# A change to a kernel

A Trainium2 kernel in raw Bass for eight cores. Each change is traced through the code before it is run; then its result is given, and at the end why.

## The inputs

From the reference program:

~~~python
kernel_name = 'mk_adaln_d1_jaxref_r4_1ace7e'
~~~

The reference program's inputs, by name, type and shape, before any split over the cores:

~~~text
L0_attn_hidden_states: float32 [4, 512, 1024]
L0_attn_in_proj_w: float32 [1024, 4096]
L0_attn_conv_w: float32 [2048, 4]
L0_attn_conv_b: float32 [2048]
L0_attn_x_proj_w: float32 [96, 2048]
L0_attn_dt_proj_w: float32 [2048, 64]
L0_attn_dt_bias: float32 [2048]
L0_attn_A_log: float32 [2048, 16]
L0_attn_D_param: float32 [2048]
L0_attn_out_proj_w: float32 [1024, 2048]
L0_attn_dt_ln_w: float32 [64]
L0_attn_B_ln_w: float32 [16]
L0_attn_C_ln_w: float32 [16]
L0_ffn_W_res: float32 [16, 1024]
L0_ffn_W_pre: float32 [4, 1024]
L0_ffn_W_post: float32 [4, 1024]
L0_ffn_H_res_base: float32 [4, 4]
L0_ffn_H_pre_base: float32 [4]
L0_ffn_H_post_base: float32 [4]
L0_ffn_gate: float32 [1]
L0_ffn_W_branch: float32 [256, 256]
L0_c: float32 [4, 1024]
L0_wmod: float32 [1024, 6144]
~~~

## The kernel

This version passes the check below. Parts that the changes do not touch are left out, as marked.

~~~python
from contextlib import ExitStack
import concourse.bass as bass
from concourse import mybir
F32, F32R = mybir.dt.float32, mybir.dt.float32r
ALU = mybir.AluOpType
ACT = mybir.ActivationFunctionType
AX = mybir.AxisListType.X
CORES = 8
P = 128
B, L, H = 4, 512, 1024
DIN, N, K, R = 2048, 16, 4, 64
TM = B * L // CORES
T = 2 * TM
M0 = T - TM
TT, MT = T // P, TM // P
KH, KD = H // P, DIN // P
E = R + 2 * N
S, C = 4, 256
NL = S * S + 2 * S
# ... lines 20 to 39 stand in the diff
OUT_STEP = 2
PASSES = ((0, 0), (0, 1), (1, 0))
ON_PE = 3
BALANCE_ASK = 7
class Steps:
    def __init__(self, eng, sem):
        self.eng, self.sem, self.n = eng, sem, 0
    def mark(self, ins):
        ins.then_inc(self.sem, 1)
        self.n += 1
# ... lines 50 to 78 stand in the diff
        with ExitStack() as first:
            def part(name, shape):
                return first.enter_context(nc.sbuf_tensor(name, shape, F32R))
            hT_parts = [part(f"hT_part{i}", [P, KH, T]) for i in range(2)]
            pairs = [part(f"w_parts{i}", [P, 2, H]) for i in range(HEAD - 1)]
            part("x_proj_place", [P, KD // 2, TM])
# ... lines 85 to 95 stand in the diff
        tmp = sb("tmp", [P, 6, T])
# ... lines 97 to 105 stand in the diff
        dtb = sb("dtb", [P, KD])
        alog = sb("alog", [P, KD, N])
        dsc = sb("dsc", [P, KD])
        dpw = sb("dpw", [R, DIN])
# ... lines 110 to 116 stand in the diff
        wlg = sb("wlg", [P, KH, NL])
# ... lines 118 to 135 stand in the diff
        modw = [dt_sb[:, 4 * r:4 * r + 4].rearrange("p (i a) t -> p i (a t)", i=2) for r in range(4)]
        c_bc, c_th, junk = (tmp[:, 2 * i:2 * i + 2].rearrange("p a t -> p (a t)") for i in range(3))
        signs = [tmp[:, 2 * i:2 * i + 2].rearrange("p a t -> p (a t)") for i in range(2)]
        cacc, cth = [tmp[:, i] for i in range(2)], [tmp[:, 2 + i] for i in range(2)]
        e_, e1_, l_ = ([tmp[:, 2 * k + i] for i in range(2)] for k in range(3))
# ... lines 141 to 150 stand in the diff
            return wring[:, i % WR]
# ... lines 152 to 156 left out
        h2 = dt_sb[:, 4:8].rearrange("p (q a) t -> p q (a t)", q=MT)
# ... lines 158 to 168 stand in the diff
        Pb, Eb = (xc_sb[:, 9, 64 + 16 * i:64 + 16 * i + MT * 2 * S] for i in range(2))
# ... lines 170 to 174 left out
        def slot_in(prefix, ring, i):
            return s[f"{prefix}{i % ring}"], 16 * (i // ring + 1)
        @block.sync
        def _(sp):
# ... lines 179 to 183 left out
            def load_mod_cols(k):
                if k >= 4:
                    sp.wait_ge(s["modc_done"], k - 3)
                sp.dma_start(modw[k % 4], w_mod_cols[k]).then_inc(s[f"modw_in{k % 4}"], 16)
            def used(i):
                if i < W_Z:
                    return s["w_split"], i - W_X + 1
# ... lines 191 to 198 stand in the diff
                    sp.wait_ge(*used(i - WR))
                if i < W_MOD:
                    src = w_in[i].rearrange("p k c -> p (k c)")
                elif i < W_OUT:
                    src = w_mod[(i - W_MOD) // QUARTERS, (i - W_MOD) % QUARTERS]
                else:
                    src = w_out[i - W_OUT]
                sem, _ = slot_in("w_in", WR, i)
# ... lines 207 to 215 stand in the diff
            load_mod_cols(1)
# ... lines 217 to 229 left out
            for dst, src in later:
# ... lines 231 to 238 stand in the diff
            loaded = W_Z + WR
# ... lines 240 to 250 stand in the diff
            sp.dma_start(out[0], x1[:, 0]).then_inc(s["out_st"], 16)
            sp.wait_ge(s["out_ready"], ON_PE)
            sp.dma_start(out[1], x1[:, 1]).then_inc(s["out_st"], 16)
            sp.wait_ge(s["out_st"], 16 * MT)
        @block.tensor
        def _(pe):
# ... lines 257 to 290 left out
            for kt in range(HEAD, KD):
# ... lines 292 to 295 left out
                else:
                    ssm(2 * (kt - HEAD))
# ... lines 298 to 327 stand in the diff
                    pe.wait_ge(s["sum_done"], MT * (N * (g + 1) - 1) + tt + 1)
# ... lines 329 to 364 stand in the diff
                        mm = pe.matmul(ps[2 * tt + half][:], z_sb[:, kt, tt * P:(tt + 1) * P],
                                       wslot(W_OUT + kt)[:, half * 512:(half + 1) * 512], start=(kt == 0), stop=(kt == KD - 1))
                        if kt == KD - 1:
                            mm.then_inc(s["out_mm"], 1)
                if MT - 1 in tiles and kt < KD - 1:
# ... lines 370 to 384 stand in the diff
            for tt in range(MT):
                for kt in range(KD - GK, KD):
                    project_out(kt, [tt])
            for tt in range(MT):
                pe.wait_ge(s["h2_done"], tt + 1)
                for j in range(2):
                    bank = 4 + j
# ... lines 392 to 423 left out
        def _(act):
            own = Steps(act, s["act_own"])
# ... lines 426 to 462 left out
            act.activation(ssq[0:E, :], ps[6][0:E, :], ACT.Square).then_inc(s["ssq_done"], 1)
            act.wait_ge(s["ms_done"], 1)
            own.link(act.activation(ssq[0:E, :], ps[7][0:E, :], ACT.Ln))
            act.activation(ssq[0:E, :], ssq[0:E, :], ACT.Exp, scale=-0.5).then_inc(s["rstd_rms"], 1)
# ... lines 467 to 522 stand in the diff
                own.link(act.activation(sm[:, 1, tt:tt + 1], sm[:, 0, tt:tt + 1], ACT.Ln))
                act.activation(sm[:, 1, tt:tt + 1], sm[:, 1, tt:tt + 1], ACT.Exp, scale=-0.5).then_inc(s["rstd2_ready"], 1)
# ... lines 525 to 527 left out
                act.activation(sq_out, h2[:, tt], ACT.Square, accum_out=Lall[:, tt, NL:NL + 1]).then_inc(s["ssq2_done"], 1)
# ... lines 529 to 565 left out
        def _(pool):
            def split_w(kt):
                pool.wait_ge(s["w_high"], kt + 1)
                pool.tensor_tensor(w_parts(kt)[:, 1], wslot(W_X + kt), w_parts(kt)[:, 0].bitcast(F32), ALU.subtract).then_inc(s["w_split"], 1)
# ... lines 570 to 573 left out
                pool.tensor_tensor(hT_parts[1][:, k, :], hT[:, k, :], hT_parts[0][:, k, :].bitcast(F32), ALU.subtract).then_inc(s["hT_split"], 1)
# ... lines 575 to 578 left out
                    split_w(HEAD)
# ... lines 580 to 596 stand in the diff
            for tt in range(MT):
# ... lines 598 to 602 left out
                pool.tensor_tensor(yp[:, tt], yp[:, tt], rows[:, 3], ALU.mult).then_inc(s["pool_own"], 1)
# ... lines 604 to 606 left out
        def _(dve):
            own = Steps(dve, s["dve_own"])
            def ts(out_, in_, a, b_, op0, op1=None):
                return dve.tensor_scalar(out_, in_, a, b_, op0, op1) if op1 is not None else dve.tensor_scalar(out_, in_, a, None, op0)
            def newton(r, v, t):
                own.link(dve.tensor_tensor(t, r, r, ALU.mult))
                own.link(dve.tensor_tensor(t, t, v, ALU.mult))
# ... lines 614 to 619 stand in the diff
            dve.scalar_tensor_tensor(ccol[:, 1], ccol[:, 1], 1.0, ccol[:, 0], ALU.add, ALU.mult).then_inc(s["silu_c"], 1)
            for tt in range(TT):
                dve.wait_ge(s[f"x_in{tt}"], 16)
                for half in range(2):
                    ins = dve.bn_stats(st[:, tt, half, :], x4[:, tt, 512 * half:512 * half + 512])
# ... lines 625 to 650 left out
                dve.tensor_copy(w_parts(kt)[:, 0], wslot(W_X + kt)).then_inc(s["w_high"], 1)
# ... lines 652 to 655 left out
                dve.tensor_copy(hT_parts[0][:, k, :], hT[:, k, :]).then_inc(s["hT_high"], 1)
# ... lines 657 to 666 left out
            dve.wait_ge(s["conv_in"], 16 * 4)
# ... lines 668 to 674 stand in the diff
            own.link(ts(gcol[:, 3:4], gcol[:, 2:3], -1.0, 1.0, ALU.mult, ALU.add))
# ... lines 676 to 695 left out
            def softplus(kt, part):
                i = kt % 2
                if part == 0:
                    dve.wait_ge(s["l_ready"], kt + 1)
                    own.mark(dve.scalar_tensor_tensor(e1_[i], e1_[i], 1.0, e_[i], ALU.subtract, ALU.subtract))
                elif part == 1:
                    dve.wait_ge(s["dve_own"], own.n)
                    own.mark(dve.tensor_tensor(l_[i], l_[i], e1_[i], ALU.subtract))
# ... lines 704 to 730 stand in the diff
                    ins = dve.scalar_tensor_tensor(ysum(g, tt), ps[4 + tt][:], c, ysum(g, tt), ALU.mult, ALU.add)
                ins.then_inc(s["sum_done"], 1)
            def silu_z(g):
                dve.wait_ge(s["tanh_z"], g + 1)
                dve.scalar_tensor_tensor(zgroup(g), zth[:], 1.0, zgroup(g), ALU.add, ALU.mult).then_inc(s["z_silu"], 1)
# ... lines 736 to 747 left out
            def floor_row(r, sign, part, done):
# ... lines 749 to 753 left out
                dve.wait_ge(s["dve_own"], own.n)
                if part == 1:
                    own.mark(dve.scalar_tensor_tensor(g, g, -1.0, g, ALU.mult, ALU.max))
                elif part == 2:
# ... lines 758 to 778 stand in the diff
                if step:
# ... lines 780 to 783 left out
                scan(GK * step + 3)
# ... lines 785 to 797 stand in the diff
                    floor_row(0, signs[0], n - FLOOR_STEP, "ga_ready")
# ... lines 799 to 913 left out
def kernel(**inputs):
# ... lines 915 to 918 left out
    att = {k[len("L0_attn_"):]: v for k, v in a.items() if k.startswith("L0_attn_")}
# ... lines 920 to 925 stand in the diff
    averages[E] = EPS_RMS
    w_mod = a["L0_wmod"]
    shared = {
# ... lines 929 to 932 left out
        "x_proj": cols(att["x_proj_w"].T, KD),
# ... lines 934 to 939 stand in the diff
        "averages": averages,
# ... lines 941 to 949 left out
    halves = L // TM
    maps = []
    for core in range(CORES):
        b, half = divmod(core, halves)
# ... lines 954 to 960 stand in the diff
        own = {k: np.ascontiguousarray(v) for k, v in own.items()}
# ... lines 962 to 965 left out
    build(nc, out=out, **args)
    r = run(nc, maps, core_ids=list(range(CORES)))
    return np.concatenate([r.results[core]["out_y"].reshape(TM, H) for core in range(CORES)]).reshape(B, L, H)
~~~

## The check

Each version is built for the chip and then run in the instruction-level simulator with its race detector on. The run must end, and the outputs must be finite and agree with the reference within bounds. A version can fail by a data race, a semaphore race, a deadlock, NaN or inf, wrong values, a read of memory that it has not written, or a refusal by the build. The simulator fills memory that was never written with NaN and refuses most reads of bytes that still belong to an earlier tile. The race detector takes semaphore waits and drains, with what follows from them, as order. Queue order serves between TensorE's matmuls and transposes, except in the row-tile case below; on another engine it does not order a compute instruction's write after an earlier compute instruction's read, whatever the distance. It also counts as data races, when nothing orders them, two engines on one PSUM bank and 32-partition quadrant, reads included; two matmuls from different row tiles of one tiling mode into one bank and quadrant; and two Pool instructions in which different Q7 cores both read or both write the same 16 partitions, the cores being counted from each operand's start partition. A wait on an engine's compute instruction covers its earlier compute instructions. Most reads of SBUF or PSUM bytes last written under another tensor's name are refused, padding included.

## Change 1, to the kernel above

~~~diff
--- before.py
+++ after.py
@@ -20,20 +20,24 @@
 ITERS, REFRESH, TAU = 50, 16, 0.1
 EPS_LN, EPS_RMS, EPS_FFN = 1e-5, 1e-6, 1.1920929e-07
 G_MIN = 0.25
-A_LEAST = 1e-24
-RESET = 1e28
+OFF_DIAGONAL = -1e4
 GK = 4
 NG = KD // GK
 STEPS = NG * N
-HR, VR, UR, BR, WR = 6, 4, 8, 4, 5
+QN = 4
+QUADS = NG * N // QN
+UNITS = 4 * QUADS
+KR = P // 2
+HR, VR, UR, BR, WR, ER, AR = 8, 2, 8, 4, 5, 2, 2
 HEAD = 4
 EXTRA = 2
 OTHER_MOD = 8
 QUARTERS = 4
 W_X, W_Z, W_MOD, W_OUT = 0, KD, 2 * KD, 2 * KD + OTHER_MOD * QUARTERS
 W_ALL = W_OUT + KD
-DT_GAP = 3
-DT_LAG = 2
+Z_FIRST = 4
+EARLY_UNITS = 6
+MOD_STEP = 31
 GATE_STEP = 1
 TANH_STEP, SILU_STEP = 12, 15
 FLOOR_STEP = 4
@@ -50,29 +54,54 @@
     def link(self, ins):
         self.mark(ins)
         self.eng.wait_ge(self.sem, self.n)
-def z_units(step):
-    g, n = divmod(step, N)
-    first = 4 if g == 0 else GATE_STEP + 1
-    return [g * KD // 2 + n - first] if g < 2 and first <= n < first + KD // 2 else []
-def mod_units(step):
-    g, n = divmod(step, N)
-    after_z = GATE_STEP + 1 + KD // 2
-    early = N - after_z
-    if g == 1 and n >= after_z:
-        return [n - after_z]
-    i = early + 2 * (n - GATE_STEP - 1)
-    return [i, i + 1] if g == 2 and early <= i < OTHER_MOD * QUARTERS else []
-def dt_units(step):
-    g, n = divmod(step, N)
-    return [GK * (g + 1) + n // DT_GAP] if g + 1 < NG and n % DT_GAP == 0 and n < DT_GAP * GK else []
+def units_by(step):
+    if step < -1:
+        return QN
+    return EARLY_UNITS if step < 0 else min(UNITS, 8 + 56 * step // 47)
+def prefix_units(step):
+    return range(units_by(step - 1), units_by(step))
+def unit_place(k):
+    quad, i = divmod(k, 4)
+    g, q = divmod(quad, N // QN)
+    pair, tt = divmod(i, 2)
+    return quad, g, q, pair, tt
+def full_quads(step):
+    return [k // 4 for k in prefix_units(step) if k % 4 == 3]
+def z_halves(step):
+    halves = []
+    for kt in range(Z_FIRST, KD):
+        first = 1 + 12 * (kt - Z_FIRST) // 5
+        if first <= step <= first + 1:
+            halves.append((kt, step - first))
+    return halves
+def dt_step(kt):
+    c = kt - GK
+    return 2 * c if c < GK else 3 * c - 3
+def dt_units(step, lag=0):
+    return [kt for kt in range(GK, KD) if dt_step(kt) + lag == step]
+def u_units(step):
+    units = []
+    for kt in range(GK, KD):
+        g = kt // GK
+        free = N * (g - 1) + 1 + kt % GK if g >= 2 else 0
+        if max(dt_step(kt) + 3, free) == step:
+            units.append(kt)
+    return units
+def part_units(step):
+    m, odd = divmod(step - MOD_STEP, 2)
+    return [m] if 0 <= m < OTHER_MOD and not odd else []
+def sum_units(step):
+    return part_units(step - 1)
 def out_units(step):
     g, n = divmod(step, N)
     return [n - OUT_STEP] if g == NG - 1 and OUT_STEP <= n < OUT_STEP + KD - GK else []
 def loads_used(step):
-    return W_Z + sum(len(z_units(i)) + len(mod_units(i)) + len(out_units(i)) for i in range(step))
-def build(nc, x, ident, carry, c_row, c_cols, w_in, conv_w, conv_b, x_proj, dt_proj, dt_bias, A_log, D_param,
+    z = sum(half for i in range(step) for _, half in z_halves(i))
+    mod = sum(len(part_units(i)) for i in range(step))
+    return W_Z + Z_FIRST + z + mod * QUARTERS + sum(len(out_units(i)) for i in range(step))
+def build(nc, x, ident, carry, c_row, c_cols, w_in, conv_w, conv_b, x_proj, dt_proj, dt_bias, A_log, A_diag, D_param,
           w_out, ln_w, averages, w_mod_cols, w_mod, W_logits, bases, gate, W_branch, out):
-    b_rows = nc.dram_tensor("b_rows", (N, T), F32).ap()
+    b_rows = nc.dram_tensor("b_rows", (N, TM), F32).ap()
     with ExitStack() as ctx:
         def sb(name, shape):
             return ctx.enter_context(nc.sbuf_tensor(name, shape, F32))
@@ -85,11 +114,13 @@
             pairs.append(part(f"w_parts{HEAD - 1}", [P, 2, H]))
             part("xc_place", [P, HEAD, T])
             pairs += [part(f"w_parts{HEAD + i}", [P, 2, H]) for i in range(EXTRA)]
-        u_sb = sb("u_sb", [P, UR, T])
-        vy = sb("vy", [P, VR + 2 * MT, T])
-        hring = sb("hring", [P, HR, T])
+        u_sb = sb("u_sb", [P, UR, TM])
+        hring = sb("hring", [P, HR, TM])
+        vy = sb("vy", [P, 2 * VR + 2 * MT, T])
         zth = sb("zth", [P, GK, TM])
-        bbc = sb("bbc", [P, BR, T])
+        bbc = sb("bbc", [P, BR, TM])
+        a_diag = sb("a_diag", [P, AR, GK * QN * KR])
+        ering = sb("ering", [P, ER, 2 * QN * P])
         z_sb = sb("z_sb", [P, KD, TM])
         xc_sb = sb("xc_sb", [P, KD, T])
         dt_sb = sb("dt_sb", [P, KD, T])
@@ -97,9 +128,14 @@
         wring = sb("wring", [P, WR, H])
         hT = sb("hT", [P, KH, T])
         idn = sb("idn", [P, P])
-        flags = sb("flags", [P, 2])
+        flags = sb("flags", [P, 1])
+        corner = sb("corner", [P, P])
+        ones = sb("ones", [P, 1])
+        u_pre = sb("u_pre", [P, 2, TM])
+        h0_rows = sb("h0_rows", [P, T])
+        h0 = sb("h0", [P, QUADS, QN, GK])
         ccol = sb("ccol", [P, 2, KH])
-        ccb = sb("ccb", [P, KH, P])
+        ccb = sb("ccb", [P, KH, 32])
         modc = sb("modc", [P, 2, KH])
         cw = sb("cw", [P, KD, K])
         cb = sb("cb", [P, KD])
@@ -110,7 +146,7 @@
         lnw = sb("lnw", [E, 1])
         avg = sb("avg", [E + 1, E])
         nrm = sb("nrm", [E + 1, T])
-        ccm = sb("ccm", [P, MT, 2 * N])
+        ccm = sb("ccm", [P, TT, 2 * N])
         st = sb("st", [P, TT, 2, 6])
         mv = sb("mv", [P, TT, 2])
         sm = sb("sm", [P, 3, TT])
@@ -118,18 +154,21 @@
         base = sb("base", [P, NL])
         gcol = sb("gcol", [P, 4])
         wbr = sb("wbr", [P, C // P, C])
-        ps = [ctx.enter_context(nc.psum_tensor(f"bank{i}", [P, T], F32)) for i in range(6)]
+        x_pair = ctx.enter_context(nc.psum_tensor("x_pair", [P, 2, T], F32))
+        ps = [x_pair[:, i] for i in range(2)]
+        ps += [ctx.enter_context(nc.psum_tensor(f"bank{i}", [P, T], F32)) for i in range(2, 6)]
         pair = ctx.enter_context(nc.psum_tensor("bank_pair", [P, 2, T], F32))
         ps += [pair[:, i] for i in range(2)]
         c_ps = pair[:].rearrange("p a t -> p (a t)")
         names = """early_in conv_in later_in x_in0 x_in1 x_in2 x_in3 modw_in0 modw_in1 modw_in2 modw_in3 w_in0 w_in1 w_in2
-            w_in3 w_in4 mod_part out_used tanh_c silu_c rates gate_exp var_ready rstd_ready xn_done xn_turned hT_done modc_done
+            w_in3 w_in4 out_used tanh_c silu_c rates gate_exp var_ready rstd_ready xn_done xn_turned hT_done modc_done
             tail_cut x_proj_done tap_done conv_done tanh_done xc_done ssm_done ssq_done ms_done rstd_rms nrm_done
-            b_st c_turned c_done dt_mm l_ready dt_done u_done dt_ready b_in0 b_in1 b_in2 b_in3 da_ready v_ready
+            b_st c_turned c_done dt_mm l_ready dt_done u_done b_in0 b_in1 b_in2 b_in3 da_ready v_ready
             scan_done h_turned sum_done z_mm z_ev mod_mm mod_ev conv_w_ready tanh_z z_silu y_turned gate_read gate_done out_mm
             xres_in ga_ready gb_ready var2_ready rstd2_ready h2_done ssq2_done h2_turned h2_ev logit_mm logit_ev ask answer
             pre_diag pre_turned pre_ev branch_mm y_scaled x1_done mix_diag mix_mm out_ready out_st ccb_done
-            act_own pool_own dve_own w_high w_split hT_high hT_split""".split()
+            act_own pool_own dve_own a_in0 a_in1 a_ready s_done upre_done u_turned ut_ready dt_read x_mm parts_ready sum_mm
+            e_ready w_ready c_mm c_ev h0_mm h0_ready corner_done w_high w_split hT_high hT_split""".split()
         s = {n: ctx.enter_context(nc.semaphore(n)) for n in names}
         x4 = vy[:].rearrange("p (q a) t -> p q (a t)", q=TT)
         xn = xc_sb[:, KD // 2:KD].rearrange("p (q a) t -> p q (a t)", q=TT)
@@ -141,10 +180,18 @@
         rows = hT[:].rearrange("p (r a) t -> p r (a t)", r=4)
         xpw = z_sb[:, 0:KD * E // TM].rearrange("p a t -> p (a t)").rearrange("p (k e) -> p k e", e=E)
         ssq = tmp[0:E + 1, 4]
-        def vslot(i):
-            return vy[:, i % VR]
+        def vslot(step):
+            return vy[:, 2 * (step % VR):2 * (step % VR) + 2].rearrange("p a (b t) -> p (a b) t", t=TM)
         def ysum(g, tt):
-            return vy[:, VR + (g % 2) * MT + tt]
+            return vy[:, 2 * VR + (g % 2) * MT + tt]
+        def suffix(kt):
+            return xc_sb[:, kt, 0:M0]
+        def u_turned(kt):
+            return dt_sb[:, kt, 0:M0]
+        def rates_of(quad):
+            return a_diag[:, quad % AR].rearrange("p (j n c) -> p j n c", j=GK, n=QN)
+        def weighted(k):
+            return ering[:, k % ER].rearrange("p (j n d) -> p j n d", j=2, n=QN)
         def zgroup(g):
             return z_sb[:, GK * g:GK * g + GK]
         def wslot(i):
@@ -158,11 +205,12 @@
         h2T = dt_sb[:, 8:12].rearrange("p a (b t) -> p (a b) t", t=TM)
         prod = dt_sb[:, 12:14]
         preT = dt_sb[:, 12].rearrange("p (q c) -> p q c", q=MT)
-        sq_out = hring[:, 0:2].rearrange("p a t -> p (a t)")
-        yp = hring[:, 2:6].rearrange("p (q a) t -> p q (a t)", q=MT)
+        sq_out = hring[:, 0:4].rearrange("p a t -> p (a t)")
+        yp = ering
+        mod_parts = tmp[:, 0]
         gated = [t.rearrange("p (i a) t -> p i (a t)", i=S) for t in (vy[:, 0:8], xc_sb[:, 0:8])]
         diag = tmp[:].rearrange("p a (b c) -> p (a b) c", c=P)
-        xres = u_sb[:, 0:4].rearrange("p (q a) t -> p q (a t)", q=MT)
+        xres = a_diag
         Tb = xc_sb[:, 8, 0:MT * S * S]
         Kb, Zb = (ps[6 + i][:, 0:MT * S * S] for i in range(2))
         Ub, Vb, Mb, Sb_, ub, vb, lnu, lnv = (xc_sb[:, 9, 8 * i:8 * i + MT * S] for i in range(8))
@@ -191,8 +239,7 @@
                 if i < W_MOD:
                     return s["z_mm"], i - W_Z + 1
                 if i < W_OUT:
-                    m, q = divmod(i - W_MOD, QUARTERS)
-                    return (s["mod_mm"], m + 1) if q == QUARTERS - 1 else (s["mod_part"], m * (QUARTERS - 1) + q + 1)
+                    return s["mod_mm"], (i - W_MOD) // QUARTERS + 1
                 return s["out_used"], i - W_OUT + 1
             def load_w(i):
                 if i >= WR:
@@ -207,9 +254,14 @@
                 sp.dma_start(wslot(i), src).then_inc(sem, 16)
             def load_b(step):
                 if step >= BR:
-                    sp.wait_ge(s["v_ready"], GK * (step - BR + 1))
+                    sp.wait_ge(s["v_ready"], step - BR + 1)
                 sem, _ = slot_in("b_in", BR, step)
                 sp.dma_start(bbc[:, step % BR], b_rows[step % N].partition_broadcast(P)).then_inc(sem, 16)
+            def load_rates(quad):
+                if quad >= AR:
+                    sp.wait_ge(s["e_ready"], 4 * (quad - AR + 1))
+                sem, _ = slot_in("a_in", AR, quad)
+                sp.dma_start(a_diag[:, quad % AR], A_diag[quad]).then_inc(sem, 16)
             load_mod_cols(0)
             load_w(0)
             load_w(1)
@@ -231,8 +283,11 @@
                 sp.dma_start(dst, src).then_inc(s["later_in"], 16)
             for i in range(HEAD + 1, W_Z + WR):
                 load_w(i)
+            sp.wait_ge(s["x_proj_done"], KD)
+            for quad in range(AR):
+                load_rates(quad)
             sp.wait_ge(s["nrm_done"], 1)
-            sp.dma_start(b_rows, nrm[R:R + N, :]).then_inc(s["b_st"], 16)
+            sp.dma_start(b_rows, nrm[R:R + N, M0:T]).then_inc(s["b_st"], 16)
             sp.wait_ge(s["b_st"], 16)
             for step in range(BR):
                 load_b(step)
@@ -240,11 +295,15 @@
             for step in range(STEPS):
                 if step and step + BR - 1 < STEPS:
                     load_b(step + BR - 1)
+                for quad in full_quads(step - 4):
+                    if quad + AR < QUADS:
+                        load_rates(quad + AR)
                 while loaded < min(W_ALL, loads_used(step) + WR):
                     load_w(loaded)
                     loaded += 1
-                if step == (NG - 1) * N + 1:
-                    sp.dma_start(xres, x[TT - MT:TT].rearrange("q p h -> p q h")).then_inc(s["xres_in"], 16)
+                if step == (NG - 1) * N + 4:
+                    sp.wait_ge(s["e_ready"], UNITS)
+                    sp.dma_start(xres[:], x[TT - MT:TT].rearrange("q p h -> p q h")).then_inc(s["xres_in"], 16)
             for i in range(loaded, W_ALL):
                 load_w(i)
             sp.wait_ge(s["out_ready"], 1)
@@ -298,30 +357,111 @@
                     ssm(2 * (kt - HEAD) + 1)
             for kt in range(KD - 2, KD):
                 ssm(kt)
+            DT_BANK = [0, 1, 4, 5]
+            in_pair = []
+            in_mid = []
+            def pair_free():
+                if in_pair:
+                    pe.wait_ge(*in_pair.pop())
+            def mid_free():
+                if in_mid:
+                    pe.wait_ge(*in_mid.pop())
+            def early_z(kt):
+                pe.wait_ge(*slot_in("w_in", WR, W_Z + kt))
+                if kt >= 2:
+                    pe.wait_ge(s["z_ev"], kt - 1)
+                for k in range(KH):
+                    mm = pe.matmul(ps[2 + kt % 2][:, 0:TM], wslot(W_Z + kt)[:, k * P:(k + 1) * P], hT[:, k, M0:T],
+                                   start=(k == 0), stop=(k == KH - 1))
+                mm.then_inc(s["z_mm"], 1)
+            def dt_product(kt):
+                if kt >= GK:
+                    pair_free()
+                bank = DT_BANK[kt] if kt < GK else 0
+                pe.matmul(ps[bank][:], dpw[:, kt * P:(kt + 1) * P], nrm[0:R, :], start=True, stop=True).then_inc(s["dt_mm"], 1)
+                if kt >= GK:
+                    in_pair.append((s["dt_read"], kt + 1))
+            def turn_u(kt, dst):
+                pe.wait_ge(s["upre_done"], kt + 1)
+                for tt in range(MT):
+                    mm = pe.transpose(dst[:, tt * P:(tt + 1) * P], u_pre[:, kt % 2, tt * P:(tt + 1) * P], idn[:])
+                mm.then_inc(s["u_turned"], 1)
+            def exponents(k):
+                quad, g, q, half, tt = unit_place(k)
+                if k % 4 == 0:
+                    pe.wait_ge(s["a_ready"], quad + 1)
+                pe.wait_ge(s["s_done"], GK * g + 2 * half + 2)
+                pair_free()
+                for j in range(2):
+                    kt = GK * g + 2 * half + j
+                    for r in range(2):
+                        rows_ = slice(r * KR, (r + 1) * KR)
+                        mm = pe.matmul(ps[r][:, j * TM:(j + 1) * TM], suffix(kt)[rows_, tt * P:(tt + 1) * P],
+                                       rates_of(quad)[rows_, 2 * half + j], start=True, stop=True)
+                mm.then_inc(s["x_mm"], 1)
+                in_pair.append((s["e_ready"], k + 1))
+            def contract(k):
+                quad, g, q, half, tt = unit_place(k)
+                pe.wait_ge(s["w_ready"], k + 1)
+                if k % 4 == 0 and quad:
+                    pe.wait_ge(s["c_ev"], quad)
+                for j in range(2):
+                    lo = 32 * (2 * half + j)
+                    mm = pe.matmul(ps[2][lo:lo + 32, :], ccm[:, tt, :], weighted(k)[:, j], start=(tt == 0), stop=(tt == 1))
+                mm.then_inc(s["c_mm"], 1)
+            def pick_h0(quad):
+                q = quad % (N // QN)
+                pe.wait_ge(s["c_ev"], quad + 1)
+                mid_free()
+                for i in range(QN):
+                    n = QN * q + i
+                    mm = pe.matmul(ps[3][:, TM + i * GK:TM + (i + 1) * GK], h0_rows[:, i * P:(i + 1) * P], idn[:, n::32],
+                                   start=True, stop=True)
+                mm.then_inc(s["h0_mm"], 1)
+                in_mid.append((s["h0_ready"], quad + 1))
+            early_z(0)
             pe.wait_ge(s["ssq_done"], 1)
             pe.matmul(ps[7][0:E, :], avg[:], ssq, start=True, stop=True).then_inc(s["ms_done"], 1)
+            early_z(1)
             pe.wait_ge(s["nrm_done"], 1)
-            def dt_product(kt):
-                if kt >= 2:
-                    pe.wait_ge(s["dt_done"], kt - 1)
-                pe.matmul(ps[kt % 2][:], dpw[:, kt * P:(kt + 1) * P], nrm[0:R, :], start=True, stop=True).then_inc(s["dt_mm"], 1)
-            dt_product(0)
-            for tt in range(MT):
-                mm = pe.transpose(ps[3][:, tt * 2 * N:(tt + 1) * 2 * N], nrm[R:E, M0 + tt * P:M0 + (tt + 1) * P], idn[R:E, R:E])
+            for kt in range(GK):
+                dt_product(kt)
+            for tt in range(TT):
+                mm = pe.transpose(ps[7][:, tt * 2 * N:(tt + 1) * 2 * N], nrm[R:E, tt * P:(tt + 1) * P], idn[R:E, R:E])
             mm.then_inc(s["c_turned"], 1)
-            for kt in range(1, GK):
-                dt_product(kt)
+            early_z(2)
+            for kt in range(2):
+                turn_u(kt, ps[6][:, kt * TM:(kt + 1) * TM])
+            pe.wait_ge(s["dt_read"], 2)
+            exponents(0)
+            early_z(3)
+            exponents(1)
+            pe.wait_ge(s["c_done"], 2)
+            for kt in range(2, GK):
+                turn_u(kt, ps[7][:, (kt - 2) * TM:(kt - 1) * TM])
+            exponents(2)
+            pe.wait_ge(s["z_ev"], Z_FIRST)
+            contract(0)
+            exponents(3)
+            contract(1)
+            exponents(4)
+            contract(2)
+            exponents(5)
+            contract(3)
+            pick_h0(0)
             def turn_h(step):
                 pe.wait_ge(s["scan_done"], GK * (step + 1))
                 for tt in range(MT):
                     if step:
                         pe.wait_ge(s["sum_done"], MT * (step - 1) + tt + 1)
                     g, n = divmod(step, N)
+                    if step == 0:
+                        pe.wait_ge(s["dt_read"], GK)
                     if n == 0 and g:
                         pe.wait_ge(s["gate_read"], GK * (MT * (g - 1) + tt + 1))
                     for j in range(GK):
                         mm = pe.transpose(ps[4 + tt][:, j * P:(j + 1) * P],
-                                          hring[:, (GK * step + j) % HR, M0 + tt * P:M0 + (tt + 1) * P], idn[:])
+                                          hring[:, (GK * step + j) % HR, tt * P:(tt + 1) * P], idn[:])
                     mm.then_inc(s["h_turned"], 1)
             def turn_y(g):
                 for tt in range(MT):
@@ -329,36 +469,41 @@
                     for j in range(GK):
                         mm = pe.transpose(ps[4 + tt][:, j * P:(j + 1) * P], ysum(g, tt)[:, j * P:(j + 1) * P], idn[:])
                     mm.then_inc(s["y_turned"], 1)
-            def project_z(kt):
-                pe.wait_ge(*slot_in("w_in", WR, W_Z + kt))
-                if kt >= 2:
-                    pe.wait_ge(s["z_ev"], kt - 1)
-                elif kt == 1:
-                    pe.wait_ge(s["c_done"], 1)
-                for k in range(KH):
-                    mm = pe.matmul(ps[2 + kt % 2][:, 0:TM], wslot(W_Z + kt)[:, k * P:(k + 1) * P], hT[:, k, M0:T],
+            def project_z(kt, half):
+                if half == 0:
+                    pe.wait_ge(*slot_in("w_in", WR, W_Z + kt))
+                mid_free()
+                for k in range(half * KH // 2, (half + 1) * KH // 2):
+                    mm = pe.matmul(ps[3][:, 0:TM], wslot(W_Z + kt)[:, k * P:(k + 1) * P], hT[:, k, M0:T],
                                    start=(k == 0), stop=(k == KH - 1))
-                mm.then_inc(s["z_mm"], 1)
-            def mod_rows(i):
-                m, q = divmod(i, QUARTERS)
-                if q == 0:
-                    if m == 0:
-                        pe.wait_ge(s["ccb_done"], 1)
-                    if m < 2:
-                        pe.wait_ge(s["z_ev"], KD)
-                    else:
-                        pe.wait_ge(s["mod_ev"], m - 1)
-                pe.wait_ge(*slot_in("w_in", WR, W_MOD + i))
+                if half == 1:
+                    mm.then_inc(s["z_mm"], 1)
+                    in_mid.append((s["z_ev"], kt + 1))
+            def mod_part(m):
+                if m == 0:
+                    pe.wait_ge(s["ccb_done"], 1)
+                for i in range(QUARTERS):
+                    pe.wait_ge(*slot_in("w_in", WR, W_MOD + QUARTERS * m + i))
+                pair_free()
                 for a in range(KH // QUARTERS):
-                    k = q * (KH // QUARTERS) + a
-                    mm = pe.matmul(ps[2 + m % 2][:], ccb[:, k, :], wslot(W_MOD + i)[:, a * 512:(a + 1) * 512], start=(k == 0), stop=(k == KH - 1))
-                mm.then_inc(s["mod_mm" if q == QUARTERS - 1 else "mod_part"], 1)
+                    for i in range(QUARTERS):
+                        k = i * (KH // QUARTERS) + a
+                        mm = pe.matmul(ps[0][32 * i:32 * i + 32, :], ccb[:, k, :], wslot(W_MOD + QUARTERS * m + i)[:, a * 512:(a + 1) * 512],
+                                       start=(a == 0), stop=(a == KH // QUARTERS - 1))
+                mm.then_inc(s["mod_mm"], 1)
+                in_pair.append((s["parts_ready"], m + 1))
+            def mod_sum(m):
+                if m == 0:
+                    pe.wait_ge(s["corner_done"], 4)
+                pair_free()
+                pe.matmul(ps[0][:], corner[:], mod_parts, start=True, stop=True).then_inc(s["sum_mm"], 1)
+                in_pair.append((s["mod_ev"], m + 1))
             def project_out(kt, tiles):
                 pe.wait_ge(*slot_in("w_in", WR, W_OUT + kt))
                 if kt == 0:
-                    pe.wait_ge(s["dt_done"], KD)
-                    pe.wait_ge(s["z_ev"], KD)
-                    pe.wait_ge(s["mod_ev"], OTHER_MOD)
+                    pe.wait_ge(s["h0_ready"], QUADS)
+                    pair_free()
+                    mid_free()
                 for tt in tiles:
                     pe.wait_ge(s["gate_done"], MT * (kt // GK) + tt + 1)
                     for half in range(2):
@@ -370,15 +515,31 @@
                     mm.then_inc(s["out_used"], 1)
             for step in range(STEPS):
                 g, n = divmod(step, N)
-                for kt in dt_units(step):
-                    dt_product(kt)
                 if g and n == 0:
                     turn_y(g - 1)
                 turn_h(step)
-                for kt in z_units(step):
-                    project_z(kt)
-                for i in mod_units(step):
-                    mod_rows(i)
+                units = prefix_units(step)
+                for k in units[:1]:
+                    exponents(k)
+                for k in prefix_units(step - 1):
+                    contract(k)
+                for quad in full_quads(step - 2):
+                    if quad:
+                        pick_h0(quad)
+                for kt, half in z_halves(step):
+                    project_z(kt, half)
+                for kt in dt_units(step):
+                    dt_product(kt)
+                for kt in dt_units(step, 3):
+                    pair_free()
+                    turn_u(kt, ps[0])
+                    in_pair.append((s["ut_ready"], kt + 1))
+                for m in part_units(step):
+                    mod_part(m)
+                for m in sum_units(step):
+                    mod_sum(m)
+                for k in units[1:]:
+                    exponents(k)
                 for kt in out_units(step):
                     project_out(kt, range(MT))
             turn_y(NG - 1)
@@ -467,56 +628,130 @@
             def log_part(kt):
                 i = kt % 2
                 act.wait_ge(s["dt_mm"], kt + 1)
+                src = ps[(0, 1, 4, 5)[kt] if kt < GK else 0]
                 if kt >= 2:
                     act.wait_ge(s["dt_done"], kt - 1)
-                own.link(act.activation(e_[i], ps[i][:], ACT.Abs, bias=dtb[:, kt:kt + 1]))
+                own.mark(act.activation(e_[i], src[:], ACT.Abs, bias=dtb[:, kt:kt + 1]))
+                act.activation(dt_sb[:, kt], src[:], ACT.Relu, bias=dtb[:, kt:kt + 1]).then_inc(s["dt_read"], 1)
+                act.wait_ge(s["act_own"], own.n)
                 own.link(act.activation(e_[i], e_[i], ACT.Exp, scale=-1.0))
                 own.link(act.activation(e1_[i], e_[i], ACT.Identity, bias=1.0))
-                act.activation(dt_sb[:, kt], ps[i][:], ACT.Relu, bias=dtb[:, kt:kt + 1])
                 act.activation(l_[i], e1_[i], ACT.Ln).then_inc(s["l_ready"], 1)
             def copy_z(kt):
                 act.wait_ge(s["z_mm"], kt + 1)
-                act.activation(z_sb[:, kt], ps[2 + kt % 2][:, 0:TM], ACT.Copy).then_inc(s["z_ev"], 1)
-            def copy_mod(m):
+                bank = 2 + kt % 2 if kt < Z_FIRST else 3
+                act.activation(z_sb[:, kt], ps[bank][:, 0:TM], ACT.Copy).then_inc(s["z_ev"], 1)
+            def exp_rates(quad):
+                act.wait_ge(*slot_in("a_in", AR, quad))
+                act.activation(a_diag[:, quad % AR], a_diag[:, quad % AR], ACT.Exp).then_inc(s["a_ready"], 1)
+            def copy_turned(kt, src):
+                act.wait_ge(s["u_turned"], kt + 1)
+                act.wait_ge(s["s_done"], kt + 1)
+                act.activation(u_turned(kt), src, ACT.Copy).then_inc(s["ut_ready"], 1)
+            def exponentials(k):
+                act.wait_ge(s["x_mm"], k + 1)
+                if k >= ER:
+                    act.wait_ge(s["c_mm"], k - ER + 1)
+                act.activation(ering[:, k % ER].rearrange("p (c r j) -> p r c j", r=2, j=KR),
+                               x_pair[:].rearrange("p r (c j) -> p r c j", j=KR), ACT.Exp, scale=-1.0).then_inc(s["e_ready"], 1)
+            def take_rows(quad):
+                act.wait_ge(s["c_mm"], 4 * quad + 4)
+                if quad:
+                    act.wait_ge(s["h0_mm"], quad)
+                act.activation(h0_rows[:], ps[2][:], ACT.Copy).then_inc(s["c_ev"], 1)
+            def take_h0(quad):
+                act.wait_ge(s["h0_mm"], quad + 1)
+                act.activation(h0[:, quad], ps[3][:, TM:TM + QN * GK].rearrange("p (n j) -> p n j", n=QN), ACT.Copy).then_inc(s["h0_ready"], 1)
+            def take_parts(m):
                 act.wait_ge(s["mod_mm"], m + 1)
                 if m == 0:
+                    act.wait_ge(s["dt_done"], KD - 1)
+                act.activation(mod_parts, ps[0][:], ACT.Copy).then_inc(s["parts_ready"], 1)
+            def copy_mod(m):
+                act.wait_ge(s["sum_mm"], m + 1)
+                if m == 0:
                     act.wait_ge(s["z_mm"], KD)
-                act.activation(rows[:, m // 2, (m % 2) * 512:(m % 2 + 1) * 512], ps[2 + m % 2][:], ACT.Identity,
+                act.activation(rows[:, m // 2, (m % 2) * 512:(m % 2 + 1) * 512], ps[0][:], ACT.Identity,
                                bias=1.0 if m // 2 == 2 else 0.0, scale=0.5).then_inc(s["mod_ev"], 1)
-            def decay(step, j):
+            def decay(step, half):
                 g, n = divmod(step, N)
-                i, kt = GK * step + j, GK * g + j
-                if n == 0:
-                    act.wait_ge(s["dt_ready"], kt + 1)
-                if i >= 2:
-                    act.wait_ge(s["scan_done"], i - 1)
-                act.activation(ps[6 + i % 2][:], dt_sb[:, kt, :], ACT.Exp, scale=alog[:, kt, n:n + 1]).then_inc(s["da_ready"], 1)
+                if step:
+                    act.wait_ge(s["scan_done"], GK * (step - 1) + 2 * half + 2)
+                for j in range(2):
+                    kt = GK * g + 2 * half + j
+                    if n == 0:
+                        act.wait_ge(s["dt_done"], kt + 1)
+                    ins = act.activation(ps[6 + half][:, j * TM:(j + 1) * TM], dt_sb[:, kt, M0:T], ACT.Exp, scale=alog[:, kt, n:n + 1])
+                ins.then_inc(s["da_ready"], 1)
             def tanh_of_z(g):
                 act.preload_act_table_set("exp_and_others")
                 if g:
                     act.wait_ge(s["gate_done"], MT * g)
                 act.activation(zth[:], zgroup(g), ACT.Tanh, scale=0.5).then_inc(s["tanh_z"], 1)
+                if g < 2:
+                    act.preload_act_table_set("natural_log_exp_and_others")
+            for quad in range(AR):
+                exp_rates(quad)
+            copy_z(0)
             log_part(0)
+            copy_z(1)
             act.wait_ge(s["c_turned"], 1)
-            act.activation(ccm[:], ps[3][:, 0:MT * 2 * N].rearrange("p (q c) -> p q c", q=MT), ACT.Copy).then_inc(s["c_done"], 1)
+            act.activation(ccm[:, 0:MT], ps[7][:, 0:MT * 2 * N].rearrange("p (q c) -> p q c", q=MT), ACT.Copy, scale=flags[:, 0:1]
+                           ).then_inc(s["c_done"], 1)
+            act.activation(ccm[:, MT:TT], ps[7][:, MT * 2 * N:TT * 2 * N].rearrange("p (q c) -> p q c", q=MT), ACT.Copy
+                           ).then_inc(s["c_done"], 1)
             log_part(1)
-            for step in range(STEPS):
+            log_part(2)
+            copy_z(2)
+            for kt in range(2):
+                copy_turned(kt, ps[6][:, kt * TM:(kt + 1) * TM])
+            exponentials(0)
+            log_part(3)
+            copy_z(3)
+            exponentials(1)
+            for kt in range(2, GK):
+                copy_turned(kt, ps[7][:, (kt - 2) * TM:(kt - 1) * TM])
+            exponentials(2)
+            exponentials(3)
+            decay(0, 0)
+            decay(0, 1)
+            exponentials(4)
+            take_rows(0)
+            take_h0(0)
+            exponentials(5)
+            for step in range(1, STEPS + 2):
                 g, n = divmod(step, N)
-                for j in range(GK):
-                    decay(step, j)
-                    if step == 0 and j + 2 < GK:
-                        log_part(j + 2)
-                    if n == TANH_STEP and j == 0:
+                if step < STEPS:
+                    decay(step, 0)
+                units = prefix_units(step - 2) if step > 1 else ()
+                for k in units[:1]:
+                    exponentials(k)
+                if step < STEPS:
+                    decay(step, 1)
+                    if n == TANH_STEP:
                         tanh_of_z(g)
-                for kt in dt_units(step - 1):
-                    if kt % GK == 0 and g:
-                        act.preload_act_table_set("natural_log_exp_and_others")
+                for kt in dt_units(step - 2):
                     log_part(kt)
-                for kt in z_units(step - 2):
-                    copy_z(kt)
-                for i in mod_units(step - 2):
-                    if i % QUARTERS == QUARTERS - 1:
-                        copy_mod(i // QUARTERS)
+                for kt in dt_units(step - 2, 3):
+                    copy_turned(kt, ps[0][:, 0:M0])
+                for m in part_units(step - 2):
+                    take_parts(m)
+                for m in sum_units(step - 2):
+                    copy_mod(m)
+                for k in units[1:]:
+                    exponentials(k)
+                for quad in full_quads(step - 3):
+                    if quad:
+                        take_rows(quad)
+                for quad in full_quads(step - 4):
+                    if quad:
+                        take_h0(quad)
+                for kt, half in z_halves(step - 2):
+                    if half:
+                        copy_z(kt)
+                for k in prefix_units(step - 1):
+                    if k % 4 == 0 and k // 4 >= AR:
+                        exp_rates(k // 4)
             act.preload_act_table_set("natural_log_exp_and_others")
             for tt in range(MT):
                 act.wait_ge(s["var2_ready"], tt + 1)
@@ -580,17 +815,32 @@
             for kt in range(HEAD + 1, KD):
                 split_w(kt)
             pool.wait_ge(s["silu_c"], 2)
-            pool.tensor_copy(ccb[:], ccol[:, 1].rearrange("p (k o) -> p k o", o=1).to_broadcast([P, KH, P])).then_inc(s["ccb_done"], 1)
-            for step in range(STEPS):
+            pool.tensor_copy(ccb[:], ccol[:, 1].rearrange("p (k o) -> p k o", o=1).to_broadcast([P, KH, 32])).then_inc(s["ccb_done"], 1)
+            def weigh(k):
+                quad, g, q, half, tt = unit_place(k)
+                lo = GK * g + 2 * half
+                pool.wait_ge(s["e_ready"], k + 1)
+                u = dt_sb[:, lo:lo + 2, tt * P:(tt + 1) * P].rearrange("p j (o d) -> p j o d", o=1).to_broadcast([P, 2, QN, P])
+                pool.tensor_tensor(weighted(k), weighted(k), u, ALU.mult).then_inc(s["w_ready"], 1)
+            def make_v(step):
                 g, n = divmod(step, N)
                 pool.wait_ge(*slot_in("b_in", BR, step))
-                for j in range(GK):
-                    i, kt = GK * step + j, GK * g + j
-                    if n == 0:
-                        pool.wait_ge(s["u_done"], kt + 1)
-                    if i >= VR:
-                        pool.wait_ge(s["scan_done"], i - VR + 1)
-                    pool.tensor_tensor(vslot(i), u_sb[:, kt % UR], bbc[:, step % BR], ALU.mult).then_inc(s["v_ready"], 1)
+                if n == 0:
+                    pool.wait_ge(s["u_done"], GK * (g + 1))
+                if step >= VR:
+                    pool.wait_ge(s["scan_done"], GK * (step - VR + 1))
+                lo = GK * g % UR
+                b = bbc[:, step % BR].rearrange("p (o t) -> p o t", o=1).to_broadcast([P, GK, TM])
+                pool.tensor_tensor(vslot(step), u_sb[:, lo:lo + GK], b, ALU.mult).then_inc(s["v_ready"], 1)
+            weigh(0)
+            weigh(1)
+            make_v(0)
+            weigh(2)
+            weigh(3)
+            for step in range(1, STEPS):
+                make_v(step)
+                for k in prefix_units(step - 2):
+                    weigh(k)
             pool.wait_ge(s["gb_ready"], 1)
             pool.wait_ge(s["h2_done"], MT)
             pool.wait_ge(s["ask"], BALANCE_ASK)
@@ -614,6 +864,11 @@
                 own.link(ts(t, t, -0.5, 1.5, ALU.mult, ALU.add))
                 own.link(dve.tensor_tensor(r, r, t, ALU.mult))
             dve.memset(nrm[E:E + 1, :], 1.0)
+            own.mark(dve.memset(ones[:], 1.0))
+            own.mark(dve.memset(corner[:], 0.0))
+            dve.wait_ge(s["dve_own"], own.n)
+            for i in range(4):
+                dve.memset(corner[32 * i:32 * i + 1, :], 1.0).then_inc(s["corner_done"], 1)
             dve.wait_ge(s["early_in"], 16 * 4)
             dve.wait_ge(s["tanh_c"], 2)
             dve.scalar_tensor_tensor(c_ps, c_th, 1.0, c_bc, ALU.add, ALU.mult).then_inc(s["silu_c"], 1)
@@ -668,7 +923,7 @@
             ts(cw[:], cw[:], 0.5, None, ALU.mult).then_inc(s["conv_w_ready"], 1)
             ts(cb[:], cb[:], 0.5, None, ALU.mult).then_inc(s["conv_w_ready"], 1)
             dve.wait_ge(s["rates"], 1)
-            own.mark(ts(alog[:], alog[:], A_LEAST, -1.0, ALU.max, ALU.mult))
+            own.mark(ts(alog[:], alog[:], -1.0, None, ALU.mult))
             dve.wait_ge(s["gate_exp"], 1)
             own.link(ts(gcol[:, 1:2], gcol[:, 1:2], 1.0, None, ALU.add))
             own.link(dve.reciprocal(gcol[:, 2:3], gcol[:, 1:2]))
@@ -704,27 +959,40 @@
                 else:
                     dve.wait_ge(s["dve_own"], own.n)
                     dve.tensor_tensor(dt_sb[:, kt], dt_sb[:, kt], l_[i], ALU.add).then_inc(s["dt_done"], 1)
+            def suffix_sums(kt):
+                dve.wait_ge(s["dt_done"], kt + 1)
+                if kt >= 2:
+                    dve.wait_ge(s["u_turned"], kt - 1)
+                dve.tensor_tensor(u_pre[:, kt % 2], dt_sb[:, kt, 0:M0], xc_sb[:, kt, 0:M0], ALU.mult).then_inc(s["upre_done"], 1)
+                dve.wait_ge(s["upre_done"], kt + 1)
+                own.mark(dve.memset(xc_sb[:, kt, M0 - 1:M0], 0.0))
+                dve.tensor_tensor_scan(xc_sb[:, kt, M0 - 2::-1], ones[:, 0:1].to_broadcast([P, M0 - 1]), dt_sb[:, kt, M0 - 1:0:-1], 0.0, ALU.mult, ALU.add
+                                       ).then_inc(s["s_done"], 1)
             def make_u(kt):
                 dve.wait_ge(s["dt_done"], kt + 1)
                 if kt >= UR:
-                    dve.wait_ge(s["v_ready"], GK * N * (kt // GK - 1))
-                dve.tensor_tensor(u_sb[:, kt % UR], dt_sb[:, kt], xc_sb[:, kt], ALU.mult).then_inc(s["u_done"], 1)
-            def reset_state(kt):
-                dve.wait_ge(s["u_done"], kt + 1)
-                ts(dt_sb[:, kt, M0:M0 + 1], dt_sb[:, kt, M0:M0 + 1], flags[:, 1:2], None, ALU.add).then_inc(s["dt_ready"], 1)
+                    dve.wait_ge(s["v_ready"], N * (kt // GK - 1))
+                dve.tensor_tensor(u_sb[:, kt % UR], dt_sb[:, kt, M0:T], xc_sb[:, kt, M0:T], ALU.mult).then_inc(s["u_done"], 1)
             def scan(i):
-                step = i // GK
-                dve.wait_ge(s["v_ready"], i + 1)
-                dve.wait_ge(s["da_ready"], i + 1)
+                step, j = divmod(i, GK)
+                g, n = divmod(step, N)
+                if j == 0:
+                    dve.wait_ge(s["v_ready"], step + 1)
+                    if n % QN == 0:
+                        dve.wait_ge(s["h0_ready"], step // QN + 1)
+                if j % 2 == 0:
+                    dve.wait_ge(s["da_ready"], i // 2 + 1)
                 if i >= HR:
                     dve.wait_ge(s["h_turned"], MT * ((i - HR) // GK + 1))
-                dve.tensor_tensor_scan(hring[:, i % HR], ps[6 + i % 2][:], vslot(i), 0.0, ALU.mult, ALU.add).then_inc(s["scan_done"], 1)
+                bank, half = 6 + j // 2, j % 2
+                dve.tensor_tensor_scan(hring[:, i % HR], ps[bank][:, half * TM:(half + 1) * TM], vslot(step)[:, j], h0[:, step // QN, n % QN, j:j + 1],
+                                       ALU.mult, ALU.add).then_inc(s["scan_done"], 1)
             def add_state(step, tt):
                 g, n = divmod(step, N)
                 dve.wait_ge(s["h_turned"], MT * step + tt + 1)
                 if step == 0:
-                    dve.wait_ge(s["c_done"], 1)
-                c = ccm[:, tt, N + n:N + n + 1]
+                    dve.wait_ge(s["c_done"], 2)
+                c = ccm[:, MT + tt, N + n:N + n + 1]
                 if n == 0:
                     ins = ts(ysum(g, tt), ps[4 + tt][:], c, None, ALU.mult)
                 else:
@@ -758,21 +1026,15 @@
                     own.mark(ts(g, g, G_MIN, None, ALU.max))
                 else:
                     dve.scalar_tensor_tensor(g, sign, -1.0, g, ALU.add, ALU.mult).then_inc(s[done], 1)
-            def time_step(kt):
+            for kt in range(GK):
                 for part in range(3):
                     softplus(kt, part)
+                suffix_sums(kt)
                 make_u(kt)
-                reset_state(kt)
-            time_step(0)
-            time_step(1)
             for step in range(STEPS):
                 g, n = divmod(step, N)
                 scan(GK * step)
-                if step == 0:
-                    time_step(2)
                 scan(GK * step + 1)
-                if step == 0:
-                    time_step(3)
                 if g and n == GATE_STEP:
                     for tt in range(MT):
                         skip(g - 1, tt)
@@ -785,13 +1047,14 @@
                 if g and n == GATE_STEP + 1:
                     for tt in range(MT):
                         gate_sums(g - 1, tt)
-                for j in range(GK if g + 1 < NG else 0):
-                    kt, part = GK * (g + 1) + j, n - DT_GAP * j - DT_LAG
-                    if 0 <= part < 3:
-                        softplus(kt, part)
-                    if part == 3:
-                        make_u(kt)
-                        reset_state(kt)
+                for kt in dt_units(step, 2):
+                    softplus(kt, 0)
+                    softplus(kt, 1)
+                for kt in dt_units(step, 3):
+                    softplus(kt, 2)
+                    suffix_sums(kt)
+                for kt in u_units(step):
+                    make_u(kt)
                 if n == SILU_STEP:
                     silu_z(g)
                 if g == NG - 1 and FLOOR_STEP <= n < FLOOR_STEP + 4:
@@ -920,6 +1183,11 @@
     ffn = {k[len("L0_ffn_"):]: v for k, v in a.items() if k.startswith("L0_ffn_")}
     def cols(w, k):
         return w.reshape(k, P, *w.shape[1:]).swapaxes(0, 1)
+    def diagonal(w):
+        d = np.full((NG, N // QN, 2, KR, GK, QN, KR), OFF_DIAGONAL, np.float32)
+        for c in range(KR):
+            d[:, :, :, c, :, :, c] = w.reshape(NG, GK, 2, KR, N // QN, QN)[:, :, :, c].transpose(0, 3, 2, 1, 4)
+        return d.reshape(QUADS, P, GK * QN * KR)
     averages = np.zeros((E + 1, E), np.float32)
     for lo, hi in ((0, R), (R, R + N), (R + N, E)):
         averages[lo:hi, lo:hi] = 1.0 / (hi - lo)
@@ -934,6 +1202,7 @@
         "dt_proj": att["dt_proj_w"].T,
         "dt_bias": cols(att["dt_bias"], KD),
         "A_log": cols(att["A_log"], KD),
+        "A_diag": diagonal(att["A_log"]),
         "D_param": cols(att["D_param"], KD),
         "w_out": att["out_proj_w"].T.reshape(KD, P, H),
         "ln_w": np.concatenate([att["dt_ln_w"], att["B_ln_w"], att["C_ln_w"]]).reshape(E, 1),
@@ -954,7 +1223,7 @@
         tokens = att["hidden_states"][b].reshape(halves, TM, H)
         own = {
             "x": np.concatenate([tokens[0], tokens[half]]).reshape(TT, P, H),
-            "carry": np.tile(np.array([[1.0, 0.0] if half else [0.0, RESET]], np.float32), (P, 1)),
+            "carry": np.full((P, 1), 1.0 if half else 0.0, np.float32),
             "c_row": a["L0_c"][b],
             "c_cols": a["L0_c"][b].reshape(KH, P).T,
         }
~~~

### Trace

1. The diff, in order.
- Constants: HR 8, VR 2, ER 2, AR 2, QUADS = 16, UNITS = 64, KR = 64, MOD_STEP 31; new schedules `units_by`, `full_quads`, `z_halves`, `dt_step`, `part_units`.
- SBUF: u_sb, hring and bbc become TM wide; a_diag, ering, corner, ones, u_pre, h0_rows and h0 are new; ccb shrinks and ccm grows.
- PSUM: `x_pair` holds banks 0 and 1, bank2 to bank5 are single, `pair` holds 6 and 7.
- Aliases: vslot, suffix, u_turned, yp = ering, xres = a_diag, mod_parts = tmp[:, 0].
- SP: B rows cut to M0:T, `load_rates`, xres gated on e_ready.
- PE: exponents, contract, pick_h0, split project_z, mod_part and mod_sum, with `in_pair` and `in_mid` as bank guards.
- ACT: matching evacuations. Pool: weigh and make_v. DVE: suffix_sums, and scans seeded from h0.
- Host: `diagonal`, and carry of one column.

2. Does SBUF still hold it? u_sb 8192, hring 8192, vy 16384, zth 4096, bbc 4096, a_diag 8192 and ering 8192 end at 57344, which is where x_proj_place starts in the first stack, so z_sb keeps its place. z_sb, xc_sb, dt_sb, tmp, wring and hT end at 188416. The small tensors from idn to wbr add 23116, giving 211532. Against about 208 KiB, a little over 1 KB is free. It fits. PSUM takes 2 + 4 + 2 banks, all eight.

3. Is the rate matrix correct? `d[:, :, :, c, :, :, c]` has shape (NG, 4, 2, GK, QN), and the right side transposes to the same. A row is r*64 + c, and suffix(kt) rows r*64..r*64+63 match. The two row tiles write `ps[r]`, so different banks. `exponentials` reorders (r, c, j) into (c, r, j), which is the (j, n, d) that `weighted` reads. Off-diagonal rates are exp(-1e4) = 0. Sound.

4. Do the suffix sums race? u_pre reads xc first; `dve.wait_ge(s["upre_done"], kt + 1)` then guards the memset and the scan. The scan writes 254..0 from dt 255..1, 255 elements each, and leaves element 255 to the memset. `copy_turned` overwrites dt[0:M0] only after `s["s_done"]`. `weigh` waits only on e_ready, but the ACT copies for its kt come earlier in the queue: for k = 18 (kt 6, 7), kt 7 is copied at ACT loop step 6 + 3 + 2 = 11 and exponentials(18) runs at 12. A wait on an engine's compute instruction covers its earlier compute instructions. No race there.

5. Does ACT overwrite bank 6 or 7 in decay(0, ·) unordered after its own copy_turned reads? exponentials(3) waits x_mm 4. PE's exponents(3) popped `(e_ready, 3)`, which is exponentials(2), behind all four copies. The order is closed through PE.

6. Contract: quadrant lo = 32*(2*half + j) of bank 2, start at tt = 0, then tt = 1. k = 4q has pair 0 tt 0, 4q+1 has pair 0 tt 1, then pair 1. Each quadrant's start clears only that quadrant's bits. The next quad waits c_ev. mod_part likewise interleaves four groups in four different quadrants of bank 0, which are independent.

7. Mod weights: at step 31 mod_part(0) needs loads up to index W_MOD + 3 = 35. loads_used(31) = 16 + 4 + 12 = 32, plus WR is 37, so indices to 36 are loaded. pair_free at step 31 and at step 32's sum waits on take_parts at ACT step 33, whose decay(33) needs the scans of step 32, which need h_turned of step 30. No cycle shows in the printed lines; the placement of add_state inside the DVE loop is left out.

8. Bank 3 carries two things: z in columns 0:TM and picked states in TM + i*GK. project_z now runs in two halves:
`first = 1 + 12 * (kt - Z_FIRST) // 5`, half 0 at `first`, half 1 at `first + 1`, with `start=(k == 0)` only in half 0.
pick_h0 writes `ps[3][:, TM + i * GK:...]` with `start=True` on all 128 partitions. Can a pick fall between the halves? Half 0 appends nothing to in_mid, so mid_free does not hold the pick back.

9. First trips. units_by(-1) = 6, units_by(0) = 8, so prefix_units(0) = 6, 7 and full_quads(0) = [1]. Step 1: full_quads(-1) covers units 4, 5 and is empty; z_halves(1) = [(4, 0)], so k = 0..3 go into bank 3 columns 0:256. Step 2: the code order is
`for quad in full_quads(step - 2): if quad: pick_h0(quad)` and then `for kt, half in z_halves(step): project_z(kt, half)`.
So pick_h0(1) is issued, then project_z(4, 1). The pick lies inside the open z group.

10. Effect. The Trainium skill's PSUM page says a first_mm matmul clears the written bits over the whole 2 KiB bank in every quadrant it writes, not only its own columns, and that a second group's start makes the first group's next matmul overwrite its partial sum, with no error. pick_h0(1) writes M = 128, four quadrants, so the bits for columns 0:256 are cleared. In project_z(4, 1), k = 4 has start False and overwrites; k = 5..7 add to it. z for kt = 4 loses k = 0..3, half of the contraction.

11. Is it one stray step? units_by(4) = 12, so quad 2 is full at step 4 and picked at 6; kt = 6 has first = 5 and half 1 at 6: hit. units_by(7) = 16: quad 3 is picked at 9; kt = 7 has first = 8, half 1 at 9: hit. Quad 4: units_by(11) = 21, picked at 13; kt = 9's half 0 is at 13, after the pick: no hit. Quad 5: units_by(14) = 24, picked at 16; kt = 10's half 1 is at 16: hit. At least four column blocks of z are wrong on every schedule, since PE issues in program order.

12. Does a race in bank 3 raise an error before that? mid_free in half 1 waits h0_ready 2, so ACT's read of bank 3 and PE's write are ordered. Queue order serves between the TensorE instructions. The data stay finite: tanh of a truncated sum, times the sum. The truncated z gates y through `zgroup`, then passes through project_out into the output, so the error has a route out.

13. Weighing. The checked layouts, bank guards and space close. The broken accumulation in bank 3 is certain, so the run should end with finite values away from the reference. What remains open is a hidden ordering fault in the left-out lines, or a comparison too loose to see the lost half sums. The forecast is wrong values.

Verdict before the run: it gives wrong values (chance of passing: 10 in 100).

### Result

The version failed with a data race.

~~~text
PsumBankConflict: PSUM bank conflict (core 0): PE WRITE(bank_pair) and the earlier Activation READ(bank_pair) both use PSUM bank 6, partitions 0-31, and nothing orders them: the earlier instruction is Activation instruction #76 and engine PE is only synchronized with Activation instructions through #69.
Prior Instruction I-3114 : ACT Activation wait:S[s_done]>=1 out=[dt.float32@dt_sb_set:[[8192, 128], [1, 256]]] in=[dt.float32@bank_pair_set:[[1024, 128], [1, 256]], 0, 1, 0] func=ActivationFunctionType.Copy  update:S[ut_ready]++1
Current Instruction I-944 :  PE Matmult wait:S[upre_done]>=2 out=[dt.float32@bank_pair_set+256:[[1024, 128], [1, 128]]] in=[dt.float32@idn_set:[[128, 128], [1, 128]], dt.float32@u_pre_set+256:[[512, 128], [1, 128]]] start_tensor_calc=True stop_tensor_calc=True is_transpose=True tile_size=(128, 128) tile_position=(0, 0) 
~~~

## Trying a fix

Activation #76 is `copy_turned(0)`: after `u_turned` 1 it reads columns 0:256 of bank 6. PE I-944 is `turn_u(1)`, writing columns 256:512 of that bank after only `upre_done` 2; PE knows Activation through #69. Change 1's paired startup transposes and per-kt wait set this off; bank 7 repeats it for kt 2 and 3. Each read can be made to follow both writes, so ACT's count fits. Step 5 checked only decay.

Two hidden faults are also printed. Steps 9 to 11 rightly find `pick_h0` inside open z groups; running both halves without a pick between cures that. SP preloads quads 0 and 1, but `full_quads` never yields quad 0, so rates for quad 2 are never loaded and `exp_rates(2)` starves. One `load_rates(AR)` supplies them.

~~~diff
--- before.py
+++ after.py
@@ -292,4 +292,5 @@
             for step in range(BR):
                 load_b(step)
+            load_rates(AR)
             loaded = W_Z + WR
             for step in range(STEPS):
@@ -528,5 +529,7 @@
                         pick_h0(quad)
                 for kt, half in z_halves(step):
-                    project_z(kt, half)
+                    if half:
+                        for part in range(2):
+                            project_z(kt, part)
                 for kt in dt_units(step):
                     dt_product(kt)
@@ -646,5 +649,5 @@
                 act.activation(a_diag[:, quad % AR], a_diag[:, quad % AR], ACT.Exp).then_inc(s["a_ready"], 1)
             def copy_turned(kt, src):
-                act.wait_ge(s["u_turned"], kt + 1)
+                act.wait_ge(s["u_turned"], kt + 1 if kt >= GK else 2 * (kt // 2) + 2)
                 act.wait_ge(s["s_done"], kt + 1)
                 act.activation(u_turned(kt), src, ACT.Copy).then_inc(s["ut_ready"], 1)
~~~

ACT now reads bank 6 after `u_turned` 2 and bank 7 after 4; the needed `log_part` calls precede those waits. Each z group closes before another pick, and `loads_used` already counts only half 1. The added load waits for `e_ready` 4, reachable before step 0 without later SP loads. Space is unchanged. Left-out lines or another ordering fault hidden by the early stop remain the main risk, so passing is somewhat more likely than not. Chance of passing: 62 in 100.

The patched version deadlocked.

~~~text
DeadlockException: Deadlock detected!
simulate(): machine quiescent with 41 timeline(s) still parked — deadlock:
  Core 0: PE waits for ACT, ACT waits for PE.
  Core 0: PE is stuck at I-1106 (Matmult, kernel.py:478): h0_ready (Sem208) is 1 and must be >= 2. ACT I-3228 (Activation, kern
~~~

### A second try, on top of the first

The bank-6 report is gone, and a deadlock it hid now shows; the first patch fell short by leaving ACT's order. The message is cut at ACT's instruction. At PE step 2, `pick_h0(1)` queues `h0_ready` 2, then `project_z` waits for it in `mid_free`, before `dt_product(5)`. ACT takes quad 1 at step 4, but only after `log_part(5)`, which waits for `dt_mm` 6. That closes the cycle.

`take_rows` has the same slip: at PE step 12, `contract(20)` waits for `c_ev` 5 ahead of `dt_product(9)`, while ACT step 14 puts `log_part(9)` ahead of `take_rows(4)`. Both takes must precede ACT's time-step work, in PE's order. Moving them mends every occurrence without changing PE's bank guards.

~~~diff
--- before.py
+++ after.py
@@ -734,4 +734,10 @@
                     if n == TANH_STEP:
                         tanh_of_z(g)
+                for quad in full_quads(step - 3):
+                    if quad:
+                        take_rows(quad)
+                for quad in full_quads(step - 4):
+                    if quad:
+                        take_h0(quad)
                 for kt in dt_units(step - 2):
                     log_part(kt)
@@ -744,10 +750,4 @@
                 for k in units[1:]:
                     exponentials(k)
-                for quad in full_quads(step - 3):
-                    if quad:
-                        take_rows(quad)
-                for quad in full_quads(step - 4):
-                    if quad:
-                        take_h0(quad)
                 for kt, half in z_halves(step - 2):
                     if half:
~~~

ACT step 4 now signals `h0_ready` 2 before `log_part(5)`, and step 14 signals `c_ev` 5 before `log_part(9)`. Their inputs come from PE work ahead of the blocked waits, and the ring of two needs only older contractions. No space or count changes. The remaining risk is a dependency in the left-out DVE lines or a race beyond step 2, which no run has reached; the traced order favours a pass. Chance of passing: 68 in 100.

The patched version passed the check.

The run confirms that the kernel with both patches completes and agrees with the reference; it was not run on a chip. The patches cure the faults; no run tested a hunk alone. They give up the overlap of the first copy in each shared bank with the second transpose, and the z product's split over two steps. The last forecast's "beyond step 2, which no run has reached" holds for PE; by the code, ACT had reached loop step 4.

## Why change 1 failed

The check and the Trainium skill's PSUM page decide it: two engines on one bank and quadrant need order, reads included, and disjoint columns do not help. Before the change no u transposes existed, and ACT's read of the C transposes in `ps[3]` waited for the last one. The page reports `PSUM_COLLISION` and wrong reads on silicon where such accesses overlap. For the hang, an in-order queue cannot reach an increment queued behind a wait that itself needs that increment.

The trace in hindsight. No step compared PE's second startup `turn_u` with ACT's first copy. Step 5 tested banks 6 and 7 only against `decay`, and step 4 followed `copy_turned` only for `dt_sb`. Step 13's "bank guards ... close" assumed guards that `turn_u` lacks: its one wait is `pe.wait_ge(s["upre_done"], kt + 1)`.

Step 7's "No cycle shows" missed two hangs. Units 0 to 3 precede step -1, so quad 0 never counts as full and quad 2's rates are never loaded. Only `load_rates(4)` could raise `a_in0` to the awaited 32, and it needs `e_ready` 12, behind that wait. The other hang is the order of ACT's takes. Step 12 used the wait for `h0_ready` 2 as order without asking whether ACT could reach its increment; the second run shows that it could not. Step 7 also misnames its waits: `in_pair` makes `mod_part(0)` wait for `e_ready` 44 and the first `mod_sum` for `e_ready` 45, while the wait for `parts_ready` 1 falls to `exponents(44)`, ahead of that sum.

The bank 3 fault of steps 8 to 11 recounts correctly: hits at steps 2, 6, 9 and 16, with quads 7 and 8 adding steps 23 and 26, within "at least four". The patched version removes it by running both z halves in one step. By the code the hangs come before those values are compared, so step 13's "the run should end with finite values" is false as well.

To carry over. When two tiles share one PSUM bank and 32-partition quadrant and are written by successive PE instructions, check that the first tile's reader waits for the last write, or that PE waits for the reader. Check that a step-driven load schedule covers the units issued before its first step. For each wait that serves as a guard, check that the other engine's queue can reach the increment without needing work queued behind that wait.
